# A change to a kernel

A Trainium2 kernel in raw Bass. Each change is traced through the code before it is run; then its result is given, and at the end why.

## The inputs

From the reference program:

~~~python
kernel_name = 'mk_xattn_ffn_d2_seqx_r4_28ab5e'
~~~

The reference program's inputs, by name, type and shape:

~~~text
x: float32 [4, 512, 256]
ctx_1024: float32 [4, 512, 256]
L0_xattn_Wq: float32 [256, 256]
L0_xattn_bq: float32 [256]
L0_xattn_Wk: float32 [256, 256]
L0_xattn_bk: float32 [256]
L0_xattn_Wv: float32 [256, 256]
L0_xattn_bv: float32 [256]
L0_xattn_Er: float32 [512, 16]
L0_ffn_ln1_w: float32 [256]
L0_ffn_ln1_b: float32 [256]
L0_ffn_ln2_w: float32 [256]
L0_ffn_ln2_b: float32 [256]
L0_ffn_Wqkv: float32 [256, 768]
L0_ffn_bqkv: float32 [768]
L0_ffn_Wo: float32 [256, 256]
L0_ffn_bo: float32 [256]
L0_ffn_gate_W: float32 [256, 8]
L0_ffn_fc1_w: float32 [8, 1024, 256]
L0_ffn_fc1_b: float32 [8, 1024]
L0_ffn_fc2_w: float32 [8, 256, 1024]
L0_ffn_fc2_b: float32 [8, 256]
L1_xattn_Wq: float32 [256, 16, 64]
L1_xattn_bq: float32 [16, 64]
L1_xattn_Wk: float32 [256, 16, 64]
L1_xattn_bk: float32 [16, 64]
L1_xattn_Wv: float32 [256, 16, 64]
L1_xattn_bv: float32 [16, 64]
L1_xattn_Wo: float32 [16, 64, 256]
L1_xattn_bo: float32 [256]
L1_ffn_router_w: float32 [16, 256]
L1_ffn_router_b: float32 [16]
L1_ffn_expert_w: float32 [16, 256, 256]
~~~

## The kernel

This version passes the check below. Parts that the changes do not touch are left out, as marked.

~~~python
from contextlib import ExitStack
import concourse.bass as bass
from concourse import mybir
ALU = mybir.AluOpType
ACT = mybir.ActivationFunctionType
AX = mybir.AxisListType
F32 = mybir.dt.float32
F32R = mybir.dt.float32r
BF16 = mybir.dt.bfloat16
I32 = mybir.dt.int32
P = 128
D = 256
DK = D // P
B, S = 4, 512
T = B * S
TB = T // P
RT = S // P
# ... lines 18 to 50 left out
    M_USES += [("ot", _n - 1)] * (_n >= 1) + [("mx", _n + 1)] * (_n + 1 < NJ)
    M_USES += [H_STEP7.get(_n)] * (_n in H_STEP7)
M_AT = {use: i for i, use in enumerate(M_USES)}
M_W = {use: i for i, use in enumerate([_u for _u in M_USES if _u[0] != "p"])}
T_USES = []
for _n in range(B + 3):
    T_USES += [("t", _n, _k) for _k in range(DK) if _n < B]
    T_USES += [("w", 2 * (_n - 1) + _i) for _i in range(2) if 0 <= _n - 1 < B]
    T_USES += [("i",)] * (_n == 1)
    T_USES += [("n", _n - 2, _k) for _k in range(DK) if 0 <= _n - 2 < B]
    T_USES += [("g", _n - 3)] * (_n >= 3)
T_USES += [("g", B - 1)] * (("g", B - 1) not in T_USES)
T_AT = {use: i for i, use in enumerate(T_USES)}
NTB = 4
MIX_FIRST = [0, 1, 2, 3, 4, 5, 6, 8, 9, 10, 11, 7, 12, 13, 14, 15]
def sums_order(order):
    sums = [(order[0], 0)]
    for before, tb in zip(order, order[1:]):
        sums += [(tb, 0), (before, 1)]
    return sums + [(order[-1], 1)]
SUMS0 = sums_order(MIX_FIRST)
def head_of(g, j):
    return g // 2 * 2 * HQ + 2 * j + g % 2
def columns_of(g):
    return slice(g // 2 * P, g // 2 * P + P), slice(DH0 * (g % 2), DH0 * (g % 2) + DH0)
NUA = RT * HQ // 2
A_USES = [("l", 0), ("l", 1), ("q", 0), ("k", 0), ("q", 1)] + [("v", _t) for _t in range(RT)] + [("l", 2), ("l", 3)]
for _n in range(NJ + 1):
    A_USES += [("k", (_n + 1) // 2)] * (_n % 2 == 1 and _n + 1 < NJ)
    A_USES += [("h", _n // 2 - 3)] * (_n in (8, 12, 16))
    A_USES += [("q", (_n + 4) // 2)] * (_n % 2 == 0 and _n + 4 < NJ)
    A_USES += [("h", (_n - 7) // 2)] * (_n in (7, 11, 15))
    A_USES += [("v", _n + RT)] * (_n < TB - RT)
    A_USES += [("l", _i) for _i in range(4, TB // 2)] * (_n == 0)
    A_USES += [("p", _n - 1), ("o", _n - 1)] * (_n >= 1)
A_AT = {use: i for i, use in enumerate(A_USES)}
A_W = {use: i for i, use in enumerate([_u for _u in A_USES if _u[0] != "p"])}
A_GROUPS, A_UPTO, A_BY = [], [], {"act": 0, "dve": 0}
for _t in range(NJ * NUA):
    _r, _pr = divmod(_t % NUA, 2)
    for _js in ([(0, 1)] if _r < 2 else [(0,), (1,)]):
        _who = "act" if (_r, _pr) == (3, 0) else "dve"
        A_BY[_who] += 1
        A_GROUPS.append((_t, _js, _who, A_BY[_who]))
    A_UPTO.append(len(A_GROUPS))
A_DONE = {}
for _t, _js, _who, _k in A_GROUPS:
    A_DONE.setdefault((_t // 2), {})[_who] = _k
def last_tile(e):
    return (TOP0 * T + (e + 1) * (P - 1)) // P - 1
NC1 = B * HP
NST = NC1 * RT
VG, NV1 = 4, 6
def _v_chunks(s):
    m, r = divmod(s, RT)
    if m == 0:
        return []
    if s < NST and r == 2 and m % VG in (2, 3) and m // VG + 1 < NC1 // VG:
        return [RT * (m // VG + 1) + m % VG - 2]
    if s < NST and r >= 2 and m % VG == 0:
        return [RT * (m // VG) + r]
    return []
def _uses_c(s):
    m, r = divmod(s, RT)
    b, w = divmod(m - HP - 1, HP)
    uses = [("kq"[r:r + 1], m + 1)] * (r < 2 and 0 < m + r and m + 1 < NC1) + [("v", i) for i in _v_chunks(s)]
    uses += [("m", m - 2)] * (r == 3 and 4 <= m < 2 * B + 2) + [("o", b * RT + w)] * (r == 3 and 0 <= b < B and w < RT)
    return uses + [("n", 2 * b + w - 4)] * (r == 3 and 0 <= b < B and w in (4, 5)) + [("g", b)] * (r == 3 and 0 <= b < B and w == 6)
C_STEP = [_uses_c(_s) for _s in range(NST + 40)]
SHORT = ("m", "n", "g")
C_PAIR = [C_STEP[_s] + C_STEP[_s + 1] for _s in range(0, NST, 2)]
C_USES = [("k", 0), ("k", 1)] + [("v", _i) for _i in range(RT)] + [("m", 0), ("q", 0, 0), ("m", 1), ("q", 0, 1)] + [_use for _uses in C_STEP for _use in _uses]
G_AT = {_use: _i for _i, _use in enumerate(C_USES)}
N_G = len(C_USES)
def _weight_splits(m):
    uses = [("wk", m + 2)] * (m + 2 < NC1) + [("wv", m // VG + 1)] * (m % VG == 1 and m // VG + 1 < NC1 // VG)
    return uses + [("ct", m // HP + 1)] * (m % HP == 2 and m // HP + 1 < B)
LOWS = [("ct", 0), ("wk", 0), ("wk", 1), ("wv", 0), ("k", 0), ("k", 1), ("q", 0, 0), ("q", 0, 1)]
for _m in range(NC1):
    LOWS += [("k", _m + 1)] * (0 < _m < NC1 - 1) + [("q", _m + 1)] * (_m < NC1 - 1) + _weight_splits(_m)
# ... lines 131 to 136 stand in the diff
for _name, _n in [("bq0", 2), ("bk0", 2), ("ln1w", 2), ("ln1b", 2), ("ln2w", 2), ("ln2b", 2), ("bqkv", 6),
                  ("bq1", HP), ("bk1", HP)]:
    COLS[_name] = _at
    _at += _n
NCOLS = _at
def build(nc, A, out):
    with ExitStack() as ctx:
        sem = lambda name: ctx.enter_context(nc.semaphore(name))
        base = nc.sbuf_base + 31 & ~31
        at = [base]
        def region(nbytes):
            o = at[0]
            at[0] += nbytes + 31 & ~31
            assert at[0] <= nc.sbuf_usable_end, at[0]
            return o
        def place(name, shape, dt, o=None):
            n = 1
            for s in shape[1:]:
                n *= s
            nbytes = n * (2 if dt == BF16 else 4)
            return nc.alloc_sbuf_tensor_at(name, shape, dt, offset=region(nbytes) if o is None else o)
        KB = 1024
        X = place("X", [P, TB, D], F32)
        rQB = region(32 * KB)
        rKT = region(16 * KB)
        rR1 = region(32 * KB)
        NT = place("NT", [P, DK, T], F32)
        rVE = region(TB * H0 * VW0 * 4)
        rPT = region(28 * KB)
        rPb = region(8 * KB)
        rW0 = region(6 * KB)
        rWF = region(8 * KB)
        rQS = region(8 * KB)
        rnrm = region(4 * KB)
        nrm = place("nrm", [P, 4, D], F32, rnrm)
        VE = place("VE", [P, TB, H0, VW0], F32, rVE)
        Hs = place("Hs", [P, TB, D], F32, rKT)
        ON = place("ON", [P, TB, D], F32, rR1 + 16 * KB)
        EN = [place(f"EN{r}", [P, HQ, P * r + P], F32, rQB + KB * r * (r + 1)) for r in range(RT)]
        OSa = [place(f"OSa{i}", [P, S], F32, rQB + 20 * KB + 2 * KB * i) for i in range(2)]
        QPa = [place(f"QPa{i}", [P, S], F32, rQB + 24 * KB + 2 * KB * i) for i in range(3)]
        CTA = place("CTA", [P, DK, T], F32, rKT)
        SR = [place(f"SR{r}", [P, HQ, P * r + P], F32, rR1 + KB * r * (r + 1)) for r in range(RT)]
        SN = [place(f"SN{i}", [P, S], F32, rR1 + 20 * KB + 2 * KB * i) for i in range(6)]
        PTa = [[place(f"PTa{i}_{r}", [P, HQ, P * r + P], F32, rPT + 20 * KB * i + KB * r * (r + 1)) for r in range(RT)]
               for i in range(2)]
        WAq = place("WAq", [P, DK, D], F32, rWF)
        WAk = place("WAk", [P, DK, D], F32, rWF + 2 * KB)
        WAv = place("WAv", [P, DK, D], F32, rQS)
        Ka = [place(f"Ka{i}", [P, S], F32, o) for i, o in enumerate((rQS + 2 * KB, rQS + 4 * KB, rWF + 6 * KB))]
        ErP = [place("ErP0", [P, S], F32, rQS + 6 * KB), place("ErP1", [P, S], F32, rWF + 4 * KB)]
        tmpA = [place(f"tmpA{i}", [P, RT, HQ * DH0], F32, rnrm + KB * i) for i in range(2)]
        bpad = place("bpad", [P, 2, 16], F32)
        hmask = place("hmask", [P, 2], F32)
        bq0s = place("bq0s", [P, 2], F32)
        WFs = place("WFs", [P, DK, 2 * D], F32, rWF)
        WFv = place("WFv", [P, DK, D], F32, rQS)
        WO = place("WO", [P, DK, D], F32, rQS + 2 * KB)
        KP = place("KP", [P, HGS, T], F32, rQB)
        QP = [place(f"QP{i}", [P, S], F32, rR1 + 2 * KB * i if i < 3 else rQS + 4 * KB) for i in range(4)]
        MX = [place(f"MX{i}", [P, RT, P], F32, rR1 + 6 * KB + 2 * KB * i) for i in range(2)]
        OS = [place(f"OS{i}", [P, S], F32, rR1 + 10 * KB + 2 * KB * i) for i in range(2)]
        maskw = place("maskw", [P, S], F32)
        PTf = [[place(f"PTf{i}_{c}", [P, HQ, S - c * P], F32, rPT + 20 * KB * i + KB * c * (9 - c)) for c in range(RT)]
               for i in range(2)]
        dump = [place("dump0", [P, S], F32), place("dump1", [P, S], F32, rnrm + 2 * KB)]
        nrmh = [place(f"nrmh{i}", [P, D], F32, o) for i, o in
                enumerate((rQB + 30 * KB, rQB + 31 * KB, rW0 + 4 * KB, rW0 + 5 * KB))]
        sdh = place("sdh", [P, 2, TB], F32)
        rsh = place("rsh", [P, 2, TB], F32)
        eps2_c = place("eps2_c", [P, 1], F32)
        EW = place("EW", [P, E0, (DK * F0 + FK * D)], F32, rQB)
        assert rPT + 16 * KB >= rQB + E0 * 16 * KB
        NM = place("NM", [P, TB, D], F32, rPT + 16 * KB)
        xin = [place(f"xin{i}", [P, D], F32, rW0 + KB * i) for i in range(2)]
        ysb = [place(f"ysb{i}", [P, D], F32, rW0 + 2 * KB + KB * i) for i in range(2)]
        xT = place("xT", [P, DK, P], F32, rW0 + 4 * KB)
        W1c = [place(f"W1c{i}", [P, DK * F0], F32, rPT + 16 * KB + 8 * KB * i) for i in range(2)]
        hT = [place(f"hT{i}", [P, FK, P], F32, rWF + 4 * KB * i) for i in range(2)]
        B1 = place("B1", [P, FK, E0], F32)
# ... lines 217 to 247 left out
        WV = halves("WV", [P, DK, VG * P], rR1 + 6 * KB, 4 * KB)
# ... lines 249 to 258 left out
        V1 = [place(f"V1_{i}", [P, VG, P], F32, rQS + 2 * KB * i if i < 4 else rPT + 16 * KB + 2 * KB * (i - 4))
# ... lines 260 to 298 left out
        xs = nc.dram_tensor("tokens_normalised", (T, D), F32, kind="Internal").ap()
        ys = nc.dram_tensor("pair_outputs", (NT0 * P, D), F32, kind="Internal").ap()
        rel = [[nc.dram_tensor(f"rel{i}_{r}", (P, HQ * (P * r + P)), F32, kind="Internal").ap() for r in range(RT)]
# ... lines 302 to 354 left out
        c_ot = sem("c_out_copied")
        c_gw = sem("c_bank_written")
        c_gr = sem("c_bank_read")
# ... lines 358 to 407 left out
        def _(sp):
# ... lines 409 to 502 left out
            def value_weights(g):
                sp.dma_start(WV[2][:], weights_of("wv1", g * VG % HP, VG)).then_inc(ld["wv1"], 16)
# ... lines 505 to 520 left out
            for m in range(NC1 - 2):
# ... lines 522 to 525 left out
                if m % VG == 1 and m // VG + 1 < NC1 // VG:
                    sp.wait_ge(c_gw, G_AT["v", m // VG * RT + RT - 1] + 1)
                    value_weights(m // VG + 1)
# ... lines 529 to 533 left out
            sp.wait_ge(c_gr, G_AT["v", NC1 // VG * RT - 1] + 1)
# ... lines 535 to 548 left out
        def _(pool):
# ... lines 550 to 605 left out
            def weights_low(use):
                kind, i = use
                pool.wait_ge(c_wh, WH_AT[use] + 1)
                low_part(WK[i % 2] if kind == "wk" else WV if kind == "wv" else CT[i % 2])
# ... lines 610 to 665 left out
        def _(pe):
# ... lines 667 to 1075 left out
            def values_to_bank(i, bank=None):
                g, c = divmod(i, RT)
                b, p = divmod(g * VG, HP)
# ... lines 1079 to 1106 left out
            def transposes_c(s):
                pe.wait_ge(c_nm, s + 1)
                for j in range(2):
                    if s:
                        pe.wait_ge(c_ptd if j else c_pta, s)
                    for c in range(RT):
                        last = nc.tensor.transpose(TR1[j][:, c * P:c * P + P], P1[s % 4][:, j, c * P:c * P + P], idf[:])
                    last.then_inc(c_tr, 1)
            def values_c(i):
                m, c = divmod(i, RT)
                if c == 0:
                    pe.wait_ge(c_pta, RT * m + RT)
                    pe.wait_ge(c_ptd, RT * m + RT)
                    if m:
                        pe.wait_ge(c_ot, m)
                chunk = m // VG * RT + c
                if m % VG == 0:
                    pe.wait_ge(c_gr, G_AT["v", chunk] + 1)
                for j in range(2):
                    o = DH1 * j
                    last = mm(OUT1[o:o + DH1, :], V1[chunk % NV1][:, m % VG, o:o + DH1], PT1[m % 2][:, j, c, :], start=(c == 0),
                              stop=(c == RT - 1), skip_group_check=True)
                if c == RT - 1:
                    last.then_inc(c_pv, 1)
            def tokens_c(t, use, i):
                bank1((use, i))
                pe.wait_ge(ln_sem[t]["nrm"], 2 * i + 2)
                for k in range(DK):
                    for x in range(2):
                        last = nc.tensor.transpose(GB[:, (2 * k + x) * P:(2 * k + x + 1) * P],
                                                   nrm[:, (2 * i + x) % 4, k * P:k * P + P], idf[:])
                last.then_inc(c_gw, 1)
            def logits_d(b):
                bank1(("g", b))
                for q in range(RT):
                    tb = b * RT + q
                    for k in range(DK):
                        last = mm(GB[:, q * E1:q * E1 + E1], NT[:, k, tb * P:tb * P + P], RW[:, k, :], start=(k == 0),
                                  stop=(k == DK - 1), skip_group_check=True)
                last.then_inc(c_gw, 1)
            def experts_d(i, tb):
                b, q = divmod(tb, RT)
                t = slice(q * P, q * P + P)
                parts = [(NThi[b], WEhi), (NThi[b], WElo), (NTlo[b], WEhi)]
                for n, (x, w) in enumerate(parts):
                    for k in range(DK):
                        last = mm(PS[tb % 8][:].rearrange("p (e n) -> p e n", e=2), x[:, k, t], w[i][:, :, k, :], start=(n + k == 0),
                                  stop=(n + k == len(parts) + DK - 2))
                last.then_inc(s_y1, 1)
            def first_turn(tb):
                pe.wait_ge(s_ws, 1)
                pe.wait_ge(s_lo, tb // RT + 1 if tb < 14 else B + 1)
                if tb < 4:
                    pe.wait_ge(c_ex, NST - 1 if tb < 2 else NST)
                elif tb < 6:
                    pe.wait_ge(c_ptd if tb == 5 else c_pta, NST)
                elif tb == 6:
                    pe.wait_ge(c_ot, NC1)
                elif tb == 7:
                    pe.wait_ge(c_gr, N_G)
                else:
                    pe.wait_ge(s_m1, SUMS0.index((tb - 8, 1)) + 1)
                experts_d(0, tb)
            keys_c(0)
            pe.wait_ge(s_e["ys"], NT0 - 1)
            down(NT0 - 1, 0, e_last)
            keys_c(1)
            for i in range(RT):
                values_to_bank(i, PS[i])
            tokens_c(3, "m", 0)
            first_queries_c(0)
            def to_bank(use):
                kind, i = use
                if kind == "k":
                    keys_c(i)
                elif kind == "q":
                    queries_c(i)
                elif kind == "v":
                    values_to_bank(i)
                elif kind == "m":
                    tokens_c(3, "m", i)
                elif kind == "o":
                    project_out(i)
                elif kind == "n":
                    tokens_c(4, "n", i)
                else:
                    logits_d(i)
            for s in range(0, NST, 2):
                uses = C_PAIR[s // 2]
                scores_c(s)
                scores_c(s + 1)
# ... lines 1198 to 1212 stand in the diff
                for use in uses[1:]:
                    to_bank(use)
            for s in range(NST, NST + 40):
                if s < NST + 2:
                    transposes_c(s - 2)
                if s < NST + 6:
                    values_c(s - 6)
                for use in C_STEP[s]:
                    to_bank(use)
                if s == NST:
                    first_turn(0)
                if s == NST + 1:
                    first_turn(1)
                if s == NST + 5:
                    first_turn(2)
                if s == AT_OUT[0]:
                    first_turn(3)
                if s == AT_OUT[1]:
                    first_turn(4)
                if s == AT_OUT[2]:
                    first_turn(5)
                if s == AT_OUT[3]:
                    first_turn(6)
                    first_turn(8)
                if s == AT_OUT[4]:
                    first_turn(9)
                if s == AT_OUT[5]:
                    first_turn(10)
                    first_turn(11)
            first_turn(7)
            for tb in range(12, TB):
                first_turn(tb)
            def turn(eq, i):
                pe.wait_ge(s_ws, eq * 2 + i + 1)
                for tb in range(TB):
                    if tb >= 8:
                        read = (2 * eq + i) * (2 * TB) + SUMS.index((tb - 8, 1)) + 1
                    elif isinstance(eq, int):
                        read = SUMS0.index((tb + 8, 1)) + 1
                    else:
                        read = (2 * eq + i - 1) * (2 * TB) + SUMS.index((tb + 8, 1)) + 1
                    pe.wait_ge(s_m1, read)
                    experts_d(i, tb)
            turn(0, 1)
            with pe.Fori(1, E1 // 4) as eq:
                for i in range(2):
                    turn(eq, i)
        @block.scalar
        def _(act):
            af = nc.scalar.activation
            act.wait_ge(s_eps, 2)
            def sqrt_a(i, tb0, tb1):
                act.wait_ge(ln_sem[0]["var"], i + 1)
                af(sd[:, tb0:tb1], mv[:, tb0:tb1, 1], ACT.Sqrt, bias=eps_c[:, 0:1]).then_inc(ln_sem[0]["sd"], 1)
            def tokens_a(i):
                act.wait_ge(a_mw, A_W["l", i] + 1)
                af(NT[:, :, 2 * i * P:2 * (i + 1) * P], MB[:].rearrange("p (k t) -> p k t", k=DK), ACT.Copy).then_inc(a_mr, 1)
            def rel_copy_first(n, r):
                q, w = n * RT + r, P * r + P
                act.wait_ge(a_e, q + 1)
                to = PTa[1][r] if n else EN[r]
                af(to[:, 0:2, :], PD[2 * q % 3][:, :, 0:w], ACT.Copy).then_inc(a_en, 1)
            def queries_a(m):
                act.wait_ge(a_mw, A_W["q", m] + 1)
                af(QPa[m % 3][:], MB[:], ACT.Identity, scale=DH0 ** -0.5, bias=bq0s[:, m % 2:m % 2 + 1])\
                    .then_inc(a_mr, 1)
            def keys_a(m):
                act.wait_ge(a_mw, A_W["k", m] + 1)
                for e in range(2):
                    last = af(Ka[(2 * m + e) % 3][:], MB[:], ACT.Identity, scale=hmask[:, e:e + 1],
                              bias=bpad[:, e, 2 + m % 2:3 + m % 2])
                last.then_inc(a_mr, 1)
            def rel_copy(n, u):
                r, pr = divmod(u, 2)
                act.wait_ge(a_e, 2 * RT + (n - 2) * NUA + u + 1)
                if pr == 0:
                    held = 0 if n == 2 else n - 1
                    act.wait_ge(a_w[held % 2][r], 16 * (held // 2 + 1))
                h = 2 * (1 - pr)
                af(EN[r][:, h:h + 2, :], PD[0][:, :, 0:P * r + P], ACT.Copy).then_inc(a_en, 1)
            def exp_a(n, u):
# ... lines 1294 to 1484 left out
            def weights_high(use):
                kind, i = use
                if kind == "wk":
                    key_weights_high(i)
                elif kind == "wv":
                    value_weights_high(i)
                else:
                    context_high(i)
            moe0_tile(NT0 - 3, 0)
            context_high(0)
            key_weights_high(0)
            moe0_tile(NT0 - 2, 1)
            key_weights_high(1)
            value_weights_high(0)
            moe0_tile(NT0 - 1, 0, last=True)
            def keys_c(m):
                act.wait_ge(c_gw, G_AT["k", m] + 1)
                c = COLS["bk1"] + m % HP
                af(K1[m % 2][:], GB[:], ACT.Identity, bias=cols[:, c:c + 1]).then_inc(c_gr, 1)
            def exp_c(s):
                act.wait_ge(c_max, s + 1)
                if s >= 4:
                    act.wait_ge(c_tr, 2 * s - 6)
                    act.wait_ge(c_rc, s - 3)
                for j in range(2):
                    last = af(P1[s % 4][:, j, :], PD[s % 2][:, j, :], ACT.Exp, bias=nm1[:, s % 4, j:j + 1],
                              accum_out=sm1[:, s % 4, j:j + 1])
                last.then_inc(c_ex, 1)
            def weights_c(s):
                m, r = divmod(s, RT)
                act.wait_ge(c_tr, 2 * s + 1)
                if r == 0 and m >= 2:
                    act.wait_ge(c_pv, m - 1)
                af(PT1[m % 2][:, 0, :, r * P:r * P + P], TR1[0][:].rearrange("p (c q) -> p c q", c=RT), ACT.Copy)\
                    .then_inc(c_pta, 1)
                if s % 2:
                    act.wait_ge(c_tr, 2 * s + 2)
                    af(PT1[m % 2][:, 1, :, r * P:r * P + P], TR1[1][:].rearrange("p (c q) -> p c q", c=RT), ACT.Copy)\
                        .then_inc(c_ptd, 1)
            def sqrt_c(t, i, t0, t1):
                act.wait_ge(ln_sem[t]["var"], i + 1)
                af(sd[:, t0:t1], mv[:, t0:t1, 1], ACT.Sqrt, bias=eps_c[:, 0:1]).then_inc(ln_sem[t]["sd"], 1)
            def tokens_c(i):
                act.wait_ge(c_gw, G_AT["m", i] + 1)
                af(NT[:, :, 2 * i * P:2 * (i + 1) * P], GB[:].rearrange("p (k t) -> p k t", k=DK), ACT.Copy).then_inc(c_gr, 1)
            def tokens_d(i):
                act.wait_ge(c_gw, G_AT["n", i] + 1)
                bank = GB[:].rearrange("p (k t) -> p k t", k=DK)
                if i >= 2 * (B - 1):
                    x = i % 2
                    af(NThi[B - 1][:, :, 2 * P * x:2 * P * (x + 1)], bank, ACT.Copy).then_inc(s_hi, 1)
                af(NT[:, :, 2 * i * P:2 * (i + 1) * P], bank, ACT.Copy).then_inc(c_gr, 1)
            def high_part(b):
                act.wait_ge(c_gw, G_AT["q", NC1 - 1] + 1)
                act.wait_ge(c_gr, G_AT["n", 2 * b + 1] + 1)
                af(NThi[b][:], NT[:, :, b * S:b * S + S], ACT.Copy).then_inc(s_hi, 1)
            def router_exp(i, t0, t1):
                act.wait_ge(s_rt["in"], i + 2)
                af(lg2[:, t0:t1, 0:E1], lg2[:, t0:t1, 0:E1], ACT.Exp).then_inc(s_rt["exp"], 1)
            keys_c(0)
            act.wait_ge(s_rt["in"], 1)
            af(lg2[:, :, 0:E0], lg2[:, :, 0:E0], ACT.Exp).then_inc(s_rt["exp"], 1)
            keys_c(1)
            for i in range(2):
                sqrt_c(3, i, 2 * i, 2 * i + 2)
                tokens_c(i)
            def outputs_c(m):
                b, p = divmod(m, HP)
                act.wait_ge(c_pv, m + 1)
                af(O1T[b % 2][:, p, :], OUT1[:], ACT.Copy).then_inc(c_ot, 1)
            def from_bank(use):
                kind, i = use
                if kind == "k":
                    keys_c(i)
                elif kind == "m":
                    tokens_c(i)
                elif kind == "n":
                    tokens_d(i)
            for s in range(0, NST, 2):
                uses = C_PAIR[s // 2]
# ... lines 1565 to 1578 stand in the diff
                for use in uses[1:]:
                    from_bank(use)
                if s in (12, 20, 28):
                    sqrt_c(3, s // 8 + 1, RT * (s // 8), RT * (s // 8) + RT)
                b, w = divmod(m - HP - 1, HP)
                if r == 0 and 0 <= b < B and w == 4:
                    sqrt_c(4, b, RT * b, RT * b + RT)
                if r == 2:
                    for use in _weight_splits(m):
                        weights_high(use)
                if m == NC1 - 1:
                    for i in range(2 * (r // 2), min(2 * (r // 2) + 2, B - 1)):
                        high_part(i)
            for s in range(NST, NST + 40):
                m, r = divmod(s, RT)
                if s < NST + 2:
                    weights_c(s - 2)
                if r == 1 and m < NC1 + 2:
                    outputs_c(m - 2)
                for use in C_STEP[s]:
                    from_bank(use)
                b, w = divmod(m - HP - 1, HP)
                if r == 1 and 0 <= b < B and w == 4:
                    sqrt_c(4, b, RT * b, RT * b + RT)
                if s == NST + 3:
                    router_exp(0, 0, 12)
            router_exp(1, 12, TB)
        @block.vector
        def _(dve):
            v = nc.vector
            done = [0]
            def link(ins):
                done[0] += 1
                ins.then_inc(chain, 1)
                dve.wait_ge(chain, done[0])
            v.memset(VE[:, :, :, DH0:VW0], 1.0).then_inc(s_init, 1)
            v.memset(lg[:], LOW).then_inc(s_init, 1)
            def stats_a(tb0, tb1):
                for tb in range(tb0, tb1):
                    last = v.bn_stats(st[:, tb, :], X[:, tb])
                link(last)
                for tb in range(tb0, tb1):
                    last = v.bn_aggr(mv[:, tb, :], st[:, tb, :])
                last.then_inc(ln_sem[0]["var"], 1)
            def rstd_a(i, tb0, tb1):
                dve.wait_ge(ln_sem[0]["sd"], i + 1)
                link(v.reciprocal(rstd[:, tb0:tb1], sd[:, tb0:tb1]))
            def normalise_a(i):
                if i >= 2:
                    dve.wait_ge(a_mw, A_W["l", i - 2] + 1)
                for tb in (2 * i, 2 * i + 1):
                    v.tensor_scalar(nrm[:, tb % 4], X[:, tb], mv[:, tb, 0:1], rstd[:, tb:tb + 1], ALU.subtract, ALU.mult)\
                        .then_inc(ln_sem[0]["nrm"], 1)
            def rel_copy_first(n, r):
                q, w = n * RT + r, P * r + P
                dve.wait_ge(a_e, q + 1)
                to = PTa[1][r] if n else EN[r]
                v.tensor_copy(to[:, 2:4, :], PD[(2 * q + 1) % 3][:, :, 0:w]).then_inc(a_end, 1)
            dve.wait_ge(ld["x0"], 16)
            dve.wait_ge(s_init, 2)
            stats_a(0, RT)
            dve.wait_ge(ld["const"], 32)
            link(v.tensor_reduce(hmask[:], idf[:].rearrange("p (j e d) -> p e j d", e=2, j=HQ), AX.XY, ALU.add))
            v.tensor_scalar(bq0s[:], cols[:, COLS["bq0"]:COLS["bq0"] + 2], DH0 ** -0.5, None, ALU.mult).then_inc(s_bp, 1)
            for e in range(2):
                last = v.tensor_scalar(bpad[:, e, :], cols[:, 0:16], hmask[:, e:e + 1], None, ALU.mult)
            link(last)
            for e in range(2):
                v.tensor_scalar(bpad[:, e, 14:16], bpad[:, e, 14:16], hmask[:, e:e + 1], -1.0, ALU.add, ALU.add)                    .then_inc(s_bp, 1)
            rstd_a(0, 0, RT)
            normalise_a(0)
            normalise_a(1)
            dve.wait_ge(ld["x1"], 16)
            stats_a(RT, TB)
            for r in range(RT):
                rel_copy_first(0, r)
            rstd_a(1, RT, TB)
            normalise_a(2)
            normalise_a(3)
            for r in range(RT):
                rel_copy_first(1, r)
# ... lines 1660 to 2016 left out
            def values_c(i, bank=GB):
                dve.wait_ge(c_gw, G_AT["v", i] + 1)
                p = i // RT * VG % HP
                v.tensor_tensor(V1[i % NV1][:], bank[:].rearrange("p (g d) -> p g d", g=VG),
                                rows1[:, p * P:p * P + VG * P].rearrange("p (g d) -> p g d", g=VG), ALU.add).then_inc(c_gr, 1)
# ... lines 2022 to 2034 left out
            def weights_c(s):
                m, r = divmod(s, RT)
                dve.wait_ge(c_tr, 2 * s + 2)
                if r == 0 and m >= 2:
                    dve.wait_ge(c_pv, m - 1)
                v.tensor_copy(PT1[m % 2][:, 1, :, r * P:r * P + P], TR1[1][:].rearrange("p (c q) -> p c q", c=RT))\
                    .then_inc(c_ptd, 1)
# ... lines 2042 to 2059 left out
                    dve.wait_ge(c_gw, G_AT["n", i - 2] + 1)
                for tb in (2 * i, 2 * i + 1):
                    v.tensor_scalar(nrm[:, tb % 4], X[:, tb], mv[:, tb, 0:1], rstd[:, tb:tb + 1], ALU.subtract, ALU.mult)\
                        .then_inc(ln_sem[4]["nrm"], 1)
            def logits_d(b):
                dve.wait_ge(c_gw, G_AT["g", b] + 1)
                v.tensor_tensor(lg[:, RT * b:RT * b + RT, 0:E1], GB[:, 0:RT * E1].rearrange("p (t e) -> p t e", e=E1),
                                rb_row[:].unsqueeze(1).to_broadcast([P, RT, E1]), ALU.add).then_inc(c_gr, 1)
            def gates_d(i, t0, t1):
                t, n = slice(t0, t1), t1 - t0
                dve.wait_ge(c_gr, G_AT["g", t1 // RT - 1] + 1)
                link(v.tensor_reduce(gA[:, t], lg[:, t, 0:E1], AX.X, ALU.max))
                v.tensor_tensor(lg2[:, t, 0:E1], lg[:, t, 0:E1], over(gA[:, t], E1, n), ALU.subtract)\
                    .then_inc(s_rt["in"], 1)
                dve.wait_ge(s_rt["exp"], i + 2)
                link(v.tensor_reduce(gA[:, t], lg2[:, t, 0:E1], AX.X, ALU.add))
                link(v.reciprocal(gB[:, t], gA[:, t]))
                link(v.tensor_tensor(lg[:, t, 0:E1], lg2[:, t, 0:E1], over(gB[:, t], E1, n), ALU.mult))
                top_mask(E1, TOP1, t0, t1)
                link(v.tensor_tensor(gat[:, t], gat[:, t], lg[:, t, 0:E1], ALU.mult))
                link(v.tensor_reduce(gA[:, t], gat[:, t], AX.X, ALU.add))
                link(v.tensor_scalar(gA[:, t], gA[:, t], EPS, None, ALU.add))
                link(v.reciprocal(gB[:, t], gA[:, t]))
                link(v.tensor_tensor(gat[:, t], gat[:, t], over(gB[:, t], E1, n), ALU.mult))
                link(v.tensor_reduce(gC[:, t], gat[:, t], AX.X, ALU.add))
                link(v.tensor_scalar(gA[:, t], gC[:, t], EPS, None, ALU.max))
                link(v.reciprocal(gB[:, t], gA[:, t]))
                link(v.tensor_tensor(gat[:, t], gat[:, t], over(gB[:, t], E1, n), ALU.mult))
                link(v.tensor_scalar(gC[:, t], gC[:, t], EPS, None, ALU.mult))
                for tb in range(t0, t1):
                    v.tensor_scalar(X[:, tb], X[:, tb], gC[:, tb:tb + 1], None, ALU.add).then_inc(s_gc, 1)
            gat_flat = gat[:].rearrange("p t e -> p (t e)")
            def split_weights(pair, i):
                if isinstance(pair, int) and pair == 0:
                    w = WE0[:]
                else:
                    w = WE[:, bass.ds(2 * pair, 2), :, :]
                v.tensor_scalar(WEhi[i][:], w, 1.0, None, ALU.mult).then_inc(s_wh, 1)
                dve.wait_ge(s_wh, pair + 1)
                v.scalar_tensor_tensor(WElo[i][:], w, 1.0, WEhi[i][:].bitcast(F32), ALU.mult, ALU.subtract)\
                    .then_inc(s_ws, 1)
            def sums_0(tb, o):
                if o == 0:
                    dve.wait_ge(s_y1, MIX_FIRST.index(tb) + 1)
                    dve.wait_ge(s_gc, tb + 1)
                else:
                    dve.wait_ge(s_m1, SUMS0.index((tb, 0)) + 1)
                v.scalar_tensor_tensor(X[:, tb], PS[tb % 8][:, o * D:o * D + D], gat[:, tb, o:o + 1], X[:, tb],
                                       ALU.mult, ALU.add).then_inc(s_m1, 1)
            keys_high(1)
            dve.wait_ge(ld["rows1"], 32)
            for i in range(RT):
                values_c(i, PS[i])
            combine(0)
            combine(1)
            normalise_c0(0)
            combine(2)
            combine(3)
            first_queries_c(0)
            normalise_c0(1)
            def from_bank(use):
                kind, i = use
                if kind == "q":
                    queries_c(i)
                elif kind == "v":
                    values_c(i)
                elif kind == "o":
                    add_out(i)
                elif kind == "g":
                    logits_d(i)
            def normalise_of(s):
                m, r = divmod(s, RT)
                b, w = divmod(m - HP - 2, HP)
                if (r, w) in ((2, 3), (0, 4)) and 0 <= b < B:
                    normalise_d(2 * b + w - 3)
            for s in range(NST + 40):
                m, r = divmod(s, RT)
                if s < NST and s % 2 == 0:
                    uses = C_PAIR[s // 2]
                    negmax_c(s)
# ... lines 2140 to 2153 stand in the diff
                            keys_high(m + 1)
                        queries_high(m + 1)
                if s == NST:
                    weights_c(s - 2)
                if s >= NST:
                    for use in C_STEP[s]:
                        from_bank(use)
                if 1 <= m < 2 * B - 1 and s % 2 == 0:
                    combine(RT + 2 * (m - 1) + r // 2)
                if s in (14, 16, 22, 24, 30, 32):
                    normalise_c0(s // 8 * 2 - (0 if s % 8 else 1))
                b, w = divmod(m - HP - 2, HP)
                if r == 0 and 0 <= b < B and w < RT:
                    stats_d(b * RT + w)
                if s >= NST:
                    normalise_of(s)
                if s == NST - 6:
                    dve.wait_ge(ld["we0"], 16 * DK)
                    dve.wait_ge(c_ot, HP * (B - 1) + 1)
                    split_weights(0, 0)
                if s == NST + 2:
                    gates_d(0, 0, 12)
                if s == AT_OUT[0] + 2:
                    sums_0(0, 0)
                    sums_0(1, 0)
                    sums_0(0, 1)
                if s == AT_OUT[1] + 2:
                    sums_0(2, 0)
                    sums_0(1, 1)
                    sums_0(3, 0)
                    sums_0(2, 1)
                if s == AT_OUT[2] + 2:
                    sums_0(4, 0)
                    sums_0(3, 1)
                if s == AT_OUT[3] + 2:
                    sums_0(5, 0)
                    sums_0(4, 1)
                if s == AT_OUT[4] + 2:
                    dve.wait_ge(ld["we1"], 16 * DK)
                    split_weights(1, 1)
                    sums_0(6, 0)
                    sums_0(5, 1)
                    sums_0(8, 0)
                    sums_0(6, 1)
                if s == AT_OUT[5] + 2:
                    sums_0(9, 0)
                    sums_0(8, 1)
                    sums_0(10, 0)
                    sums_0(9, 1)
                    sums_0(11, 0)
                    sums_0(10, 1)
            gates_d(1, 12, TB)
            sums_0(7, 0)
            sums_0(11, 1)
            sums_0(12, 0)
            sums_0(7, 1)
            sums_0(13, 0)
            sums_0(12, 1)
            sums_0(14, 0)
            sums_0(13, 1)
            sums_0(15, 0)
            sums_0(14, 1)
            sums_0(15, 1)
            def turn(eq, i, last=False):
                for tb, o in SUMS:
                    if o == 0:
                        dve.wait_ge(s_y1, (2 * eq + i) * TB + tb + 1)
                        dve.wait_ge(s_m1, (2 * eq + i) * (2 * TB))
                    else:
                        dve.wait_ge(s_m1, (2 * eq + i) * (2 * TB) + SUMS.index((tb, 0)) + 1)
                    v.scalar_tensor_tensor(X[:, tb], PS[tb % 8][:, o * D:o * D + D],
                                           gat_flat[:, bass.ds(4 * eq + 2 * i + tb * E1 + o, 1)], X[:, tb],
                                           ALU.mult, ALU.add).then_inc(s_m1, 1)
                    if (tb, o) == (2, 0) and not last:
                        split_weights(eq * 2 + i + 1, 1 - i)
            turn(0, 1)
            dve.wait_ge(ld["we"], 16 * DK)
            with dve.Fori(1, E1 // 4 - 1) as eq:
                for i in range(2):
                    turn(eq, i)
            turn(E1 // 4 - 1, 0)
            turn(E1 // 4 - 1, 1, last=True)
def kernel(**inputs):
# ... lines 2237 to 2274 left out
    for name, a in arrays.items():
        a = np.ascontiguousarray(a)
        given[f"in_{name}"] = a
        A[name] = nc.dram_tensor(f"in_{name}", a.shape, mybir.dt.from_np(a.dtype), kind="ExternalInput").ap()
    out = nc.dram_tensor("out_0", (T, D), F32, kind="ExternalOutput").ap()
# ... lines 2280 to 2282 left out
~~~

## The check

Each version is built for the chip and then run in the instruction-level simulator with its race detector on. The run must end, and the outputs must be finite and agree with the reference within bounds. A version can fail by a data race, a semaphore race, a deadlock, NaN or inf, wrong values, a read of memory that it has not written, or a refusal by the build. The simulator fills memory that was never written with NaN and refuses most reads of bytes that still belong to an earlier tile.

## Change 1, to the kernel above

~~~diff
--- before.py
+++ after.py
@@ -131,6 +131,9 @@
 LOW_AT = {_use: _i for _i, _use in enumerate(LOWS)}
 WH_AT = {_use: _i for _i, _use in enumerate([_use for _use in LOWS if _use[0] not in "kq"])}
 RH_AT = {_use: _i for _i, _use in enumerate([_use for _use in LOWS if _use[0] in "kq"])}
+def first_is_late(s):
+    kind = C_PAIR[s // 2][0][0] if C_PAIR[s // 2] else ""
+    return kind in SHORT or (kind == "v" and s // RT % VG == 0)
 AT_OUT = [NST + RT + 7 + RT * _w for _w in range(7)]
 COLS = {}
 _at = 0
@@ -1198,15 +1201,15 @@
                 if s == 0:
                     tokens_c(3, "m", 1)
                     first_queries_c(1)
-                light = not uses or uses[0][0] in SHORT
-                if s >= 2 and light:
+                early = s < 6 or not first_is_late(s)
+                for use in uses[:1] if early else ():
+                    to_bank(use)
+                if s >= 2:
                     transposes_c(s - 2)
                 if s >= 6:
                     values_c(s - 6)
                     values_c(s - 5)
-                if s >= 2 and not light:
-                    transposes_c(s - 2)
-                for use in uses[:1]:
+                for use in () if early else uses[:1]:
                     to_bank(use)
                 if s >= 2:
                     transposes_c(s - 1)
@@ -1565,14 +1568,14 @@
                 m, r = divmod(s, RT)
                 if r == 2 and m >= 2:
                     outputs_c(m - 2)
-                light = not uses or uses[0][0] in SHORT
+                early = s < 6 or not first_is_late(s)
                 exp_c(s)
-                if s >= 2 and light:
+                for use in uses[:1] if early else ():
+                    from_bank(use)
+                if s >= 2:
                     weights_c(s - 2)
                 exp_c(s + 1)
-                if s >= 2 and not light:
-                    weights_c(s - 2)
-                for use in uses[:1]:
+                for use in () if early else uses[:1]:
                     from_bank(use)
                 if s >= 2:
                     weights_c(s - 1)
@@ -2140,14 +2143,19 @@
                     negmax_c(s + 1)
                     if s == 0:
                         first_queries_c(1)
+                    early = s < 6 or not first_is_late(s)
+                    for use in uses[:1] if early else ():
+                        from_bank(use)
+                    if s >= 2:
+                        weights_c(s - 2)
                     normalise_of(s)
                     recip_c(s)
+                    for use in () if early else uses[:1]:
+                        from_bank(use)
                     normalise_c(s)
-                    if s >= 2:
-                        weights_c(s - 2)
                     recip_c(s + 1)
                     normalise_c(s + 1)
-                    for use in uses:
+                    for use in uses[1:]:
                         from_bank(use)
                     if r == 0 and m + 1 < NC1:
                         if m:
~~~

### Trace

1. The diff, hunk by hunk.
- Hunk 1 adds `first_is_late(s)` over `C_PAIR`, `SHORT`, `RT`, `VG`. It allocates no memory.
- Hunk 2 (PE): the pair's first bank use goes either before `transposes_c(s - 2)` ("early") or after `values_c(s - 5)` ("late"). It touches GB, TR1, OUT1, V1, `c_gw`, `c_gr`, `c_tr`, `c_pv`.
- Hunk 3 (ACT): an early read sits between `exp_c(s)` and `weights_c(s - 2)`; a late one follows `exp_c(s + 1)`. It touches K1, NT, PT1, P1, `c_gr`, `c_pta`, `c_ex`.
- Hunk 4 (DVE): the early read and `weights_c(s - 2)` move ahead of `normalise_of`/`recip_c(s)`. A late read sits between `recip_c(s)` and `normalise_c(s)`, and `uses[1:]` stays last. It touches GB, V1, X, lg, PT1, `c_ptd`, `c_gr`, `c_nm`.

2. Names and bank order. `C_PAIR`, `SHORT`, `RT`, `VG` are module globals defined above; `light` has no other printed user. For an empty pair (s = 2, m = 0), kind is `""` and `uses[:1]` is empty. Does any engine take GB uses in a different order from `C_USES`? All three compute the same `early`, and each does the first use and then `uses[1:]`. The order of uses therefore still matches `G_AT`, and the position relative to other work is all that changes.

3. The pairs by hand. `w == 6` and `AT_OUT` suggest HP = 8, hence NC1 = 32, NST = 128; the definition is left out.
- s = 0: `[q1]`, early through `s < 6`.
- s = 4: `[k2, q2]`, early.
- s = 10: `[v4]`, early (m = 2).
- s = 18: `[v6, v7, m2]`, m = 4, late.
- s = 22: `[m3]`, late.
- s = 38: `[m7, o0]`, late.
- s = 54: `[n0]`, late.
- s = 58: `[v16, n1]`, early.
- s = 70: `[o4]`, early.
- s = 126: `[g2]`, late.

4. Can an early value chunk overwrite a V1 slot that PE still reads? DVE `values_c` waits only for `c_gw >= G_AT["v", i] + 1`, so protection comes from PE placing the bank write after the old chunk's last matmul.
- Chunk 6 (slot 0) replaces chunk 0, last read by `values_c(12)` at s = 18. Chunk 6 is first at s = 18 with m % VG == 0, so it is late and follows `values_c(12)`.
- Chunk 7 (slot 1) against `values_c(13)`: it is in `uses[1:]`, later still.
- Chunk 8 (slot 2) is early at s = 26; chunk 2 was last read by `values_c(14)` at s = 20.
- Chunk 9 is early at s = 30; chunk 3 ended with `values_c(15)` at s = 20.
- Chunk 10 (slot 4), s = 34, late; chunk 4's last read is `values_c(28)` at s = 34.
- Chunk 12 (slot 0), early at s = 42; chunk 6 ended with `values_c(30)` at s = 36.
- Chunk 14 (slot 2), s = 50, late; chunk 8 ends with `values_c(44)` at s = 50.

The Trainium skill's TensorE page says matmuls complete in program order, so the bank's `c_gw` implies that the old reads have finished. The `VG == 0` clause covers exactly the tight cases.

5. Can the early key move overwrite K1 while it is in use? `keys_c(m+1)` on ACT writes `K1[(m+1) % 2]`, last holding m-1. PE puts the bank write after `scores_c(s)` and `scores_c(s + 1)` with s = 4m. All scores of m-1 precede it on PE, and `c_gw` carries that to ACT. PE's own key waits, the scores' waits and the low-part readers are left out; the move stays behind both scores calls.

6. Deadlock on PE at an early use. `bank1` presumably waits for the previous use to be read (left out). Except at s = 0, where it is `first_queries_c(1)` of the same pair, that use belongs to an earlier pair, and its reader finishes it within that pair on ACT or DVE. `values_to_bank(4)` at s = 10 needs the `wv` split 1. ACT issues `_weight_splits(1)` at the end of pair s = 6, and Pool follows in `LOWS` order with no need of pair 10. For k at s = 4m, `("wk", m+1)` is split in pair 4m-2. Neither closes a cycle.

7. Deadlock between ACT and PE. ACT's early k waits for PE's early k, which follows scores s and s+1. Those need exps from the previous pair, presumably (`scores_c` is left out). `weights_c(s - 2)` wants `c_tr >= 2s - 3`, from `transposes_c(s - 2)`. That wants `c_nm >= s - 1` and `c_pta`, `c_ptd >= s - 2`, all from pair s-2. `exp_c(s + 1)` now follows `weights_c(s - 2)`; it asks `c_tr >= 2s - 4`, pair s-2's work, and `c_rc >= s - 2`, also earlier. PE's `transposes_c(s - 1)` asks weights s-2 of both engines, and neither waits for it.

8. Deadlock on DVE. `weights_c(s - 2)` now precedes `recip_c(s)` and waits for `c_tr >= 2s - 2`, which needs `normalise_c(s - 2)` and `c_pta`, `c_ptd >= s - 2`, all from the previous pair. At (s - 2) % 4 == 0 it also asks `c_pv >= m - 1`, i.e. `values_c(s - 7)`, done in pair s-2. The late DVE read (v or g) stands before `normalise_c(s)`. PE reaches its late write after `values_c(s - 5)`, whose start group asks `c_pta >= s - 2` and `c_ot >= m - 1`. ACT's `outputs_c(m - 2)` opens that pair, fed by `c_pv` of earlier pairs. Nothing there asks `c_nm >= s + 1`.

9. Uses tied to normalised rows. At s = 54, PE's `tokens_c(4, "n", 0)` waits for `ln_sem[4]["nrm"] >= 2`, from `normalise_of(54)`. DVE reaches that after `weights_c(52)`, which needs PE's `transposes_c(52)`. Would an early n deadlock? It would, since PE would hold that transpose behind the n; `kind in SHORT` makes it late. For m, `normalise_c0(3)` runs at s = 16 while m3 goes to bank at s = 22, so that one has slack.

10. Early o at s = 70. `project_out(4)` needs O1T of batch 1 complete, `c_ot >= 16`. `outputs_c(15)` opens ACT's pair 70 and asks `c_pv >= 16`, given by `values_c(63)` in pair 68. The body of `project_out` is left out; no producer sits behind it. DVE's early `add_out` blocks only work that ACT's `outputs_c` does not need.

11. Semaphores and banks. `c_ptd` has two incrementers, DVE for even steps and ACT for odd. ACT's odd one follows `transposes_c(s - 1)` j = 1, which waits for `c_ptd >= s - 1`, so the order is fixed. In the pairs, `c_gr` increments are serialised by `bank1`, assuming the wait of step 6. No tile or PSUM access is new, so no new bank pairing arises. The `recip_c` and `normalise_c` bodies are left out; inserting a read between them removes no wait.

12. Weighing. No access lost its ordering in the printed lines. The riskiest move is the value-chunk write into V1 around `values_c(s - 6)`, closed by `kind == "v" and s // RT % VG == 0`; next is the n use, closed by `kind in SHORT`. The remaining risk lies in left-out waits of the `to_bank` helpers. The forecast is a pass.

Verdict before the run: it passes the check (chance of passing: 88 in 100).

### Result

The version passed the check. It also gave the right result on a Trainium2 chip.

## Why change 1 passed

A near version failed with a data race:

~~~text
RaceCondition: Single-core race (core 0)
WRITE(V1_0_209) without proper synchronization with prior op READ(V1_0_209) which is PE instruction #4522, but this WRITE is only synchronized with PE instructions through #4513.
Prior Instruction I-7631 :  PE Matmult wait:S[c_out_copied]>=3 out=[dt.float32@PS3_set:[[1024, 64], [1, 512]]] in=[dt.float32@PTb1_202_set:[[4096, 128], [1, 512]], dt.float32@V1_0_209_set+384:[[512, 128], [1, 64]]] start_tensor_calc=True stop_tensor_calc=False tile_size=(128, 64) tile_position=(0, 0) 
[cut]
~~~

From that version to this one:

~~~diff
--- before.py
+++ after.py
@@ -132,4 +132,7 @@
 WH_AT = {_use: _i for _i, _use in enumerate([_use for _use in LOWS if _use[0] not in "kq"])}
 RH_AT = {_use: _i for _i, _use in enumerate([_use for _use in LOWS if _use[0] in "kq"])}
+def first_is_late(s):
+    kind = C_PAIR[s // 2][0][0] if C_PAIR[s // 2] else ""
+    return kind in SHORT or (kind == "v" and s // RT % VG == 0)
 AT_OUT = [NST + RT + 7 + RT * _w for _w in range(7)]
 COLS = {}
@@ -1199,5 +1202,6 @@
                     tokens_c(3, "m", 1)
                     first_queries_c(1)
-                for use in uses[:1]:
+                early = s < 6 or not first_is_late(s)
+                for use in uses[:1] if early else ():
                     to_bank(use)
                 if s >= 2:
@@ -1206,4 +1210,6 @@
                     values_c(s - 6)
                     values_c(s - 5)
+                for use in () if early else uses[:1]:
+                    to_bank(use)
                 if s >= 2:
                     transposes_c(s - 1)
@@ -1563,10 +1569,13 @@
                 if r == 2 and m >= 2:
                     outputs_c(m - 2)
+                early = s < 6 or not first_is_late(s)
                 exp_c(s)
-                for use in uses[:1]:
+                for use in uses[:1] if early else ():
                     from_bank(use)
                 if s >= 2:
                     weights_c(s - 2)
                 exp_c(s + 1)
+                for use in () if early else uses[:1]:
+                    from_bank(use)
                 if s >= 2:
                     weights_c(s - 1)
@@ -2135,5 +2144,6 @@
                     if s == 0:
                         first_queries_c(1)
-                    for use in uses[:1]:
+                    early = s < 6 or not first_is_late(s)
+                    for use in uses[:1] if early else ():
                         from_bank(use)
                     if s >= 2:
@@ -2141,4 +2151,6 @@
                     normalise_of(s)
                     recip_c(s)
+                    for use in () if early else uses[:1]:
+                        from_bank(use)
                     normalise_c(s)
                     recip_c(s + 1)
~~~

Six V1 slots hold the value chunks. DVE's `values_c` overwrites a slot after only `c_gw, G_AT["v", i] + 1`, so it is safe only if PE writes the bank after its last read of the old chunk.

In the pair s = 18 the first use is `("v", 6)`, slot 0. Chunk 0 in that slot is last read by `values_c(12)`, which runs as `values_c(s - 6)` in the same pair. Here m = 4, so `kind == "v" and s // RT % VG == 0` makes the use late. PE then fills the bank behind `values_c(s - 5)`. The Trainium skill's TensorE page has matmuls complete in program order, so the bank's `c_gw` covers the read.

The near version ran `for use in uses[:1]:` before those matmuls in every pair. Its message fits this trip: the read waits for `c_out_copied` >= 3 (m = 3, c = 0) and takes `V1_0_209_set+384`, which is 3 × 128, so m % VG = 3 and j = 0. The read is #4522, and the write is synchronised only through #4513. The writer is not named; likely it is DVE's `values_c(6)`. The rule comes from the code and the message.

The trace in hindsight. Step 4 decided it: chunk 6 against `values_c(12)` at s = 18 is the pair of the near version's message, and the trace called the `VG == 0` cases tight. Recounted, the chunks, slots and pairs hold. Step 9's claim that an early n would deadlock follows from the printed waits; not run, since the near version's report is a race. HP = 8 in step 3 is inferred from printed lines. Steps 5, 6, 7, 10 and 11 leaned on left-out bodies: `scores_c`, `bank1`, `project_out`, `recip_c`, `normalise_c`. The pass, and the right result on the chip, settle those doubts for this version.

To carry over. When a bank fill is moved ahead of matmuls on PE, find each buffer whose overwrite waits only for that fill's semaphore, and check for every trip that the old contents' last matmul still precedes the fill.
